# A change to a kernel

A Trainium2 kernel in raw Bass. Each change is traced through the code before it is run; then its result is given, and at the end why.

## The kernel

This version passes the check below. Parts that the changes do not touch are left out, as marked.

~~~python
from contextlib import ExitStack
import concourse.bass as bass
from concourse import mybir
F32 = mybir.dt.float32
F32R = mybir.dt.float32r
ALU = mybir.AluOpType
ACT = mybir.ActivationFunctionType
AX = mybir.AxisListType
P = 128
BANK = 512
BLOCK_TILES = [2, 3, 3]
# ... lines 12 to 17 stand in the diff
H_LAG = 3
H_RING = 4
W_RING = 2
EPS = 1e-5
STEPS = ["u_copy", "project", "gate", "residual", "stats", "normalize", "turn", "split", "logits", "shift",
         "compare", "exp", "rank", "weights", "pick", "share", "turn_r", "copy_r"]
POST_ATTENTION = dict(zip(STEPS, [3, 5, 5, 6, 7, 9, 12, 13, 14, 15, 16, 17, 17, 18, 19, 20, 23, 24]))
POST_EXPERTS = dict(zip(STEPS, [2, 4, 5, 6, 7, 9, 12, 13, 14, 15, 16, 18, 18, 20, 22, 23, 25, 26]))
def attention_experts(nc, x, ctx, g_xattn, g_ffn, wq, bq, wk, bk, wv, bv, w1, b1, w2, b2, wr, br, out):
    _, NTOK, D = x.shape
    _, NKEY, C = ctx.shape
    HID = wq.shape[1]
    E, _, H = w1.shape
    NT = NTOK // P
    FULL = NKEY // P
    TAIL = NKEY - FULL * P
# ... lines 34 to 40 stand in the diff
    SPAN = SPAN_TILES * P
    SCALE = float(HID) ** -0.5
# ... lines 43 to 46 left out
    xv = x.rearrange("a (p t) d -> p (a t) d", t=NT)
    outv = out.rearrange("a (p t) d -> p (a t) d", t=NT)
# ... lines 49 to 66 stand in the diff
    with ExitStack() as stack:
        def sb(name, shape, dt=F32):
            return stack.enter_context(nc.sbuf_tensor(name, shape, dt))
        def sem(name):
            return stack.enter_context(nc.semaphore(name))
# ... lines 72 to 74 left out
        ctxT_hi = sb("ctxT_hi", [P, NC * P], F32R)
        ctxT_lo = sb("ctxT_lo", [P, NC * P], F32R)
        ch = ctx_hi[:, :].rearrange("p (j c) -> p j c", c=CA)
# ... lines 78 to 82 left out
        w_raw = sb("w_raw", [P, W_RING, 2, H])
        ident = sb("ident", [P, P])
# ... lines 85 to 88 left out
        NROW = E * HC + E
        rows = sb("rows", [NROW, P])
        cols = sb("cols", [P, NROW])
# ... lines 92 to 94 left out
        gates = sb("gates", [P, 2])
        tanh_g = sb("tanh_g", [P, 2])
# ... lines 97 to 100 left out
        stats = sb("stats", [P, 2, NT, 6])
        mv = sb("mv", [P, 2, NT, 2])
        veps = sb("veps", [P, 2, NT])
        rstd = sb("rstd", [P, 2, NT])
# ... lines 105 to 118 stand in the diff
        xT_hi = sb("xT_hi", [P, NTOK], F32R)
        xT_lo = sb("xT_lo", [P, NTOK], F32R)
# ... lines 121 to 126 left out
        rank = sb("rank", [P, NT, E])
# ... lines 128 to 133 left out
        rT = sb("rT", [E, NTOK])
        r_b = sb("r_b", [P, 2, SPAN])
# ... lines 136 to 141 stand in the diff
        MPAIR = ps[:, 4:6, :]
        UB = [ps[:, 6, :], ps[:, 7, :]]
        small_in, x_in, w_consts_in = sem("small_in"), sem("x_in"), sem("w_consts_in")
        ctx_in = [sem(f"ctx_in{g}") for g in range(NG)]
        w_in = [sem(f"w_in{r}") for r in range(W_RING)]
        out_done = sem("out_done")
        ident_ready, pad_zeroed, ones_ready, earlier_ready, pool_step = sem("ident_ready"), sem("pad_zeroed"), sem("ones_ready"), sem("earlier_ready"), sem("pool_step")
        column_ready = sem("column_ready")
        small_turned, small_copied, tanh_ready = sem("small_turned"), sem("small_copied"), sem("tanh_ready")
# ... lines 151 to 160 stand in the diff
        w_hi_ready, w_lo_ready = sem("w_hi_ready"), sem("w_lo_ready")
        h_made, h_ready, h_lo_ready, h_used = sem("h_made"), sem("h_ready"), sem("h_lo_ready"), sem("h_used")
        r_stored, y_scaled, y_added = sem("r_stored"), sem("y_scaled"), sem("y_added")
        r_b_in = [sem("r_b_in0"), sem("r_b_in1")]
        sum_turned, y_turned, result_ready = sem("sum_turned"), sem("y_turned"), sem("result_ready")
        dve_step = sem("dve_step")
        def width(b):
# ... lines 168 to 180 stand in the diff
            return slice(k * SPAN_TILES, (k + 1) * SPAN_TILES)
        END_PARTS = 2
        END_TILES = SPAN_TILES // END_PARTS
        def last_tiles(part):
            start = (SPANS - 1) * SPAN_TILES + part * END_TILES
# ... lines 186 to 193 stand in the diff
            return buf[:, slot, 0:len(chunks) * n].rearrange("p (k n) -> p k n", n=n)
        def hid(buf, u):
# ... lines 196 to 198 left out
        def _(sync):
# ... lines 200 to 208 left out
            sync.dma_start(wv_sb[0:C, 0:HID], wv).then_inc(w_consts_in, 16)
            sync.dma_start(wv_sb[C:CA, 0:HID], bv.rearrange("(a h) -> a h", a=1)).then_inc(w_consts_in, 16)
            sync.dma_start(wr_sb[:, :], wr).then_inc(w_consts_in, 16)
            sync.dma_start(br_sb[:, :], br.rearrange("(a e) -> a e", a=1).partition_broadcast(P)).then_inc(w_consts_in, 16)
            sync.dma_start(gates[:, 0:1], g_xattn.rearrange("(a e) -> a e", a=1).partition_broadcast(P)).then_inc(w_consts_in, 16)
# ... lines 214 to 219 stand in the diff
                slot, landed = w_raw[:, e % W_RING, :, :], w_in[e % W_RING]
                sync.dma_start(slot[:, 0, :], w1[e]).then_inc(landed, 16)
# ... lines 222 to 239 left out
        def _(pool):
            steps = [0]
            def step(ins):
                steps[0] += 1
                ins.then_inc(pool_step, 1)
                pool.wait_ge(pool_step, steps[0])
# ... lines 246 to 261 left out
            step(nc.gpsimd.memset(ch[:, FULL, C:CA].bitcast(F32), 0.0))
            nc.gpsimd.memset(ch[0:TAIL, FULL, C:CA].bitcast(F32), 1.0).then_inc(ones_ready, 1)
# ... lines 264 to 283 stand in the diff
            pool.wait_ge(column_ready, 1)
            step(nc.gpsimd.memset(earlier[:, :, :], 1.0))
# ... lines 286 to 310 left out
        def _(act):
# ... lines 312 to 316 left out
            def copy_ctxT(g):
                js = group_chunks(g)
                w = len(js) * P
                rows_ = CA if g + 1 < NG else C
                act.wait_ge(ctx_turned, g + 1)
                if g == 0:
# ... lines 323 to 332 stand in the diff
                nc.scalar.copy(ch[:, js[0]:js[-1] + 1, 0:C], raw[:, js[0]:js[-1] + 1, :]).then_inc(ctx_hi_ready, 1)
            def copy_x(b):
                act.wait_ge(x_turned, b + 1)
                nc.scalar.copy(xT[:, span(b)], UB[0][:, 0:width(b)]).then_inc(x_copied, 1)
            def copy_q(b):
                act.wait_ge(q_made, b + 1)
                nc.scalar.activation(qT[:, 0:width(b)], UB[1][:, 0:width(b)], ACT.Identity,
# ... lines 340 to 348 stand in the diff
            copy_qk(0)
            copy_ctxT(1)
            for g in range(NG):
                for b in range(1, NB):
                    for name, copy in (("turn", copy_x), ("q", copy_q), ("qk", copy_qk)):
                        if Q_STEPS[b, name] == g:
# ... lines 355 to 399 stand in the diff
                    act.wait_ge(h_made, u + 1)
                    if u >= H_RING:
# ... lines 402 to 413 stand in the diff
        def _(dve):
            steps = [0]
            def step(ins):
                steps[0] += 1
                ins.then_inc(dve_step, 1)
                dve.wait_ge(dve_step, steps[0])
# ... lines 420 to 428 left out
            def normalize(which, b):
                dve.wait_ge(rstd_ready, which * NB + b + 1)
                for t in range(FIRST_TILE[b], FIRST_TILE[b] + BLOCK_TILES[b]):
                    last = nc.vector.tensor_scalar(norm[:, t, :], tok[:, t, :], mv[:, which, t, 0:1],
                                                   rstd[:, which, t:t + 1], ALU.subtract, ALU.mult)
# ... lines 434 to 454 stand in the diff
            statistics(0, 0)
            normalize(0, 0)
            for b in range(1, NB):
                statistics(0, b)
                normalize(0, b)
# ... lines 460 to 495 stand in the diff
                                                 br_sb[:, :].unsqueeze(1).to_broadcast([P, nt, E]), ALU.add))
                    step(nc.vector.tensor_reduce(lmax[:, ts], lg[:, ts, :], AX.X, ALU.max))
# ... lines 498 to 509 stand in the diff
                                                 ALU.mult))
# ... lines 511 to 559 stand in the diff
                if part == 0:
# ... lines 561 to 573 left out
            for k in range(SPANS):
                for i in range(FU):
# ... lines 576 to 582 left out
                    nc.vector.tensor_tensor(hid(ex_lo, u), hid(ex, u), hid(ex_hi, u).bitcast(F32),
                                            ALU.subtract).then_inc(h_lo_ready, 1)
# ... lines 585 to 587 left out
                        scale_output(k - 1, E - 1)
# ... lines 589 to 595 stand in the diff
                ts = half_tiles(SPANS - 1)
# ... lines 597 to 607 left out
        def _(pe):
# ... lines 609 to 611 left out
            def turn_ctx(g, part, parts):
                js = group_chunks(g)
                size = -(-len(js) // parts)
                if part == 0:
                    pe.wait_ge(ctx_in[g], 16 if js[-1] < FULL else 32)
                    if g >= 2:
                        pe.wait_ge(ctxT_f_ready, g - 1)
                for k in range(part * size, min((part + 1) * size, len(js))):
                    ins = nc.tensor.transpose(flat(SPAIR[g % 2])[0:C, k * P:(k + 1) * P], raw[:, js[k], :], ident[:, :])
                    if k == len(js) - 1:
                        ins.then_inc(ctx_turned, 1)
# ... lines 623 to 627 left out
            def make_q(b):
                pe.wait_ge(small_copied, 1)
                pe.wait_ge(x_copied, b + 1)
                nc.tensor.matmul(UB[1][:, 0:width(b)], wq_sb[:, :], xT[:, span(b)], start=True, stop=True).then_inc(q_made, 1)
            def make_qk(b):
# ... lines 633 to 661 stand in the diff
                        pe.wait_ge(qk_copied, b)
                        turn_x(0, b, UB[0])
                    if Q_STEPS[b, "q"] == g:
# ... lines 665 to 758 stand in the diff
                    pe.wait_ge(w_lo_ready, i // HC + 1)
# ... lines 760 to 785 left out
            def turn_expert(e, tiles_, bank, done):
                for t in tiles_:
                    at = (t - tiles_[0]) * P
                    last = nc.tensor.transpose(bank[:, at:at + P], y_r[:, e % 2, t * P:(t + 1) * P], ident[:, :])
                last.then_inc(done, 1)
            for v in range(SPANS * FU + H_LAG):
                k, i = divmod(v, FU)
# ... lines 793 to 799 stand in the diff
                    turn_sum(SPANS - 1, E - 2, UB[1])
# ... lines 801 to 831 left out
~~~

## The check

Each version is built for the chip and then run in the instruction-level simulator with its race detector on. The run must end, and the outputs must be finite and agree with the reference within bounds. A version can fail by a data race, a semaphore race, a deadlock, NaN or inf, wrong values, a read of memory that it has not written, or a refusal by the build. The simulator fills memory that was never written with NaN and refuses most reads of bytes that still belong to an earlier tile.

## Change 1, to the kernel above

~~~diff
--- before.py
+++ after.py
@@ -12,6 +12,9 @@
 NB = len(BLOCK_TILES)
 FIRST_TILE = [sum(BLOCK_TILES[:b]) for b in range(NB)]
 SPANS = 2
+PASS_BLOCK = [0, 0, 1, 2]
+NP = len(PASS_BLOCK)
+FIRST_GROUPS = 3
 TRANSPOSE_GROUP = 8
 LAG = 2
 P_RING = 3
@@ -34,7 +37,11 @@
     NC = FULL + 1
     CA = C + 1
     NG = -(-NC // TRANSPOSE_GROUP)
-    UNITS = -(-NC // 2)
+    CUT = FIRST_GROUPS * TRANSPOSE_GROUP
+    PASS_CHUNKS = [range(0, CUT), range(CUT, NC)] + [range(NC)] * (NP - 2)
+    UNITS = [-(-len(c) // 2) for c in PASS_CHUNKS]
+    FIRST_UNIT = [sum(UNITS[:p]) for p in range(NP + 1)]
+    EXTRA = BLOCK_TILES[0]
     HC = H // P
     FU = E * HC
     SPAN_TILES = NT // SPANS
@@ -49,18 +56,31 @@
     ctxv = ctx[0, 0:FULL * P, :].rearrange("(p j) c -> p j c", j=FULL)
     def group_chunks(g):
         return range(g * TRANSPOSE_GROUP, min((g + 1) * TRANSPOSE_GROUP, NC))
-    def unit_chunks(i):
-        return range(2 * i, min(2 * i + 2, NC))
+    def unit_chunks(p, i):
+        return PASS_CHUNKS[p][2 * i:2 * i + 2]
+    def first_column_tile(p):
+        return NT if p == 1 else FIRST_TILE[PASS_BLOCK[p]]
+    def pass_slots(p):
+        first, end = PASS_CHUNKS[p][0] * P, min((PASS_CHUNKS[p][-1] + 1) * P, NKEY)
+        return [(t, key, min(BANK, end - key), w) for w, key in enumerate(range(first, end, BANK))
+                for t in range(BLOCK_TILES[PASS_BLOCK[p]])]
+    SLOTS = [pass_slots(p) for p in range(NP)]
+    SLOTS_BEFORE = [sum(len(s) for s in SLOTS[:p]) for p in range(NP)]
     NMAX = -(-NKEY // BANK)
-    SLOTS = [[(t, w * BANK, min(BANK, NKEY - w * BANK), w) for w in range(NMAX) for t in range(n)]
-             for n in BLOCK_TILES]
-    SLOTS_BEFORE = [sum(len(s) for s in SLOTS[:b]) for b in range(NB)]
-    MAX_ROW_UNIT = UNITS - 2
-    def slots_at(b, i):
-        if b + 1 == NB or i >= MAX_ROW_UNIT - 2:
-            return []
-        n = len(SLOTS[b + 1])
-        return range(i * n // (MAX_ROW_UNIT - 2), (i + 1) * n // (MAX_ROW_UNIT - 2))
+    EARLY_SLOTS = 6
+    MAX_DONE = {1: (0, 4), 2: (1, UNITS[1] - 3), 3: (2, UNITS[2] - 3)}
+    SLOT_PLAN = {}
+    for r, begin in ((1, 0), (2, FIRST_UNIT[0] + 6), (3, FIRST_UNIT[2])):
+        last_unit = FIRST_UNIT[MAX_DONE[r][0]] + MAX_DONE[r][1] - (1 if r > 1 else 0)
+        todo = range(EARLY_SLOTS if r == 1 else 0, len(SLOTS[r]))
+        room = last_unit - begin + 1
+        for n in range(room):
+            SLOT_PLAN.setdefault(begin + n, []).extend(
+                (r, s) for s in todo[n * len(todo) // room:(n + 1) * len(todo) // room])
+    def slots_at(u):
+        return SLOT_PLAN.get(u, [])
+    def completed_at(p, i):
+        return [r for r in MAX_DONE if MAX_DONE[r] == (p, i)]
     def split_unit(e):
         last_chunk = ((e + 1) * H - 1) // C
         return last_chunk // 2
@@ -105,14 +125,17 @@
         xT = sb("xT", [P, NTOK])
         qT = sb("qT", [P, MAXN])
         q_f = sb("q_f", [CA, NTOK])
-        q_hi = sb("q_hi", [CA, NTOK], F32R)
-        q_lo = sb("q_lo", [C, NTOK], F32R)
-        pmax = sb("pmax", [P, NT, NMAX])
-        nmax = sb("nmax", [P, NT])
+        q_hi = sb("q_hi", [CA, NTOK + EXTRA * P], F32R)
+        q_lo = sb("q_lo", [CA, NTOK + EXTRA * P], F32R)
+        pmax = sb("pmax", [P, NT + EXTRA, NMAX])
+        nmax = sb("nmax", [P, NT + EXTRA])
+        least = sb("least", [P, EXTRA])
+        to_larger = sb("to_larger", [P, 2, EXTRA])
+        weigh = sb("weigh", [P, 2, EXTRA])
+        held = sb("held", [P, EXTRA, HID + 1])
         ex = sb("ex", [P, P_RING, 2 * MAXN])
         ex_hi = sb("ex_hi", [P, P_RING, 2 * MAXN], F32R)
         ex_lo = sb("ex_lo", [P, P_RING, 2 * MAXN], F32R)
-        ctxT_f = ex[:, :, :].rearrange("p r n -> p (r n)")
         u_sb = sb("u_sb", [CA, MAXN])
         rsum = sb("rsum", [P, NT])
         gsum = sb("gsum", [P, NT])
@@ -136,6 +159,9 @@
         y_r = sb("y_r", [P, 2, SPAN])
         acc = sb("acc", [P, NTOK])
         result = norm
+        ctxT_f = [w_raw[:, 0, :, :].rearrange("p k n -> p (k n)"), w_raw[:, 1, :, :].rearrange("p k n -> p (k n)"),
+                  acc, y_r[:, :, :].rearrange("p k n -> p (k n)"), r_b[:, :, :].rearrange("p k n -> p (k n)")]
+        assert min(2 * H, NTOK, 2 * SPAN) >= TRANSPOSE_GROUP * P and W_RING == 2
         r_dram = nc.dram_tensor("routing", [E, NTOK], F32).ap()
         ps = stack.enter_context(nc.psum_tensor("ps", [P, 8, BANK], F32))
         SPAIR = [ps[:, 0:2, :], ps[:, 2:4, :]]
@@ -151,10 +177,12 @@
         rows_turned, rows_copied, psum_ones = sem("rows_turned"), sem("rows_copied"), sem("psum_ones")
         var_ready, rstd_ready, norm_ready = sem("var_ready"), sem("rstd_ready"), sem("norm_ready")
         x_turned, x_copied = sem("x_turned"), sem("x_copied")
+        q_hi_ready, q_again_ready = sem("q_hi_ready"), sem("q_again_ready")
         q_made, q_copied, qk_made, qk_copied, q_lo_ready = sem("q_made"), sem("q_copied"), sem("qk_made"), sem("qk_copied"), sem("q_lo_ready")
         ctx_turned, ctxT_hi_ready, ctxT_f_ready, ctxT_lo_ready = sem("ctx_turned"), sem("ctxT_hi_ready"), sem("ctxT_f_ready"), sem("ctxT_lo_ready")
         ctx_hi_ready, ctx_lo_ready = sem("ctx_hi_ready"), sem("ctx_lo_ready")
         max_scores, max_reduced, nmax_ready, max_row, row_ready = sem("max_scores"), sem("max_reduced"), sem("nmax_ready"), sem("max_row"), sem("row_ready")
+        to_larger_ready, weigh_ready, held_ready = sem("to_larger_ready"), sem("weigh_ready"), sem("held_ready")
         scores_ready, ex_ready, lo_ready, ex_used = sem("scores_ready"), sem("ex_ready"), sem("lo_ready"), sem("ex_used")
         u_copied, projected, resid_ready, logits_ready, soft_in, exp_ready = sem("u_copied"), sem("projected"), sem("resid_ready"), sem("logits_ready"), sem("soft_in"), sem("exp_ready")
         xT_lo_ready, routed_ready, r_turned, r_copied = sem("xT_lo_ready"), sem("routed_ready"), sem("r_turned"), sem("r_copied")
@@ -168,13 +196,16 @@
             return BLOCK_TILES[b] * P
         def tiles(b):
             return slice(FIRST_TILE[b], FIRST_TILE[b] + BLOCK_TILES[b])
+        def columns(p):
+            start = first_column_tile(p) * P
+            return slice(start, start + width(PASS_BLOCK[p]))
         def span(b):
             return slice(FIRST_TILE[b] * P, (FIRST_TILE[b] + BLOCK_TILES[b]) * P)
         Q_STEPS = {(b, step): 3 * (b - 1) + k for b in range(1, NB) for k, step in enumerate(("turn", "q", "qk"))}
         assert max(Q_STEPS.values()) < NG
         def flat(pair):
             return pair.rearrange("p k n -> p (k n)")
-        assert POST_ATTENTION["copy_r"] < UNITS
+        assert POST_ATTENTION["copy_r"] < UNITS[2] and POST_ATTENTION["gate"] < UNITS[1]
         TURN_UNIT = 8
         assert POST_EXPERTS["copy_r"] < FU
         def half_tiles(k):
@@ -186,8 +217,10 @@
             return slice(start, start + END_TILES)
         def half(k):
             return slice(k * SPAN, (k + 1) * SPAN)
-        def step_at(b, i, name):
-            return (POST_ATTENTION if b < NB - 1 else POST_EXPERTS)[name] == i
+        def step_at(p, i, name):
+            if p == 0 and name not in ("u_copy", "project", "gate"):
+                return False
+            return (POST_ATTENTION if p < NP - 1 else POST_EXPERTS)[name] == i
         def bank_of_hidden(u):
             return ps[:, u % 4, :]
         def ex_pair(buf, slot, chunks, n):
@@ -214,6 +247,7 @@
             sync.dma_start(gates[:, 1:2], g_ffn.rearrange("(a e) -> a e", a=1).partition_broadcast(P)).then_inc(w_consts_in, 16)
             sync.dma_start(rows[0:E * HC, :], b1.rearrange("e (c p) -> (e c) p", p=P)).then_inc(w_consts_in, 16)
             sync.dma_start(rows[E * HC:NROW, :], b2).then_inc(w_consts_in, 16)
+            sync.wait_ge(ctxT_lo_ready, W_RING)
             for e in range(E):
                 if e >= W_RING:
                     sync.wait_ge(w_lo_ready, e - W_RING + 1)
@@ -264,20 +298,29 @@
             pool.wait_ge(ones_ready, 1)
             for b in range(1, NB):
                 inverse_deviation(b)
-            for g in range(NG):
+            def split_ctxT(g):
                 js = group_chunks(g)
                 w = len(js) * P
                 pool.wait_ge(ctxT_f_ready, g + 1)
-                nc.gpsimd.tensor_tensor(ctxT_lo[0:C, js[0] * P:js[0] * P + w],
-                                        ctxT_f[0:C, g % 2 * TRANSPOSE_GROUP * P:g % 2 * TRANSPOSE_GROUP * P + w],
+                nc.gpsimd.tensor_tensor(ctxT_lo[0:C, js[0] * P:js[0] * P + w], ctxT_f[g % len(ctxT_f)][0:C, 0:w],
                                         ctxT_hi[0:C, js[0] * P:js[0] * P + w].bitcast(F32),
                                         ALU.subtract).then_inc(ctxT_lo_ready, 1)
-            for g in range(NG):
+            def split_ctx(g):
                 js = group_chunks(g)
                 pool.wait_ge(ctx_hi_ready, g + 1)
                 nc.gpsimd.tensor_tensor(cl[:, js[0]:js[-1] + 1, :], raw[:, js[0]:js[-1] + 1, :],
                                         ch[:, js[0]:js[-1] + 1, 0:C].bitcast(F32),
                                         ALU.subtract).then_inc(ctx_lo_ready, 1)
+            AHEAD = 3
+            for g in range(NG + AHEAD):
+                if g < NG:
+                    split_ctxT(g)
+                if g == AHEAD:
+                    pool.wait_ge(qk_copied, 1)
+                    nc.gpsimd.tensor_tensor(q_lo[0:C, columns(1)], q_f[0:C, span(0)],
+                                            q_hi[0:C, columns(1)].bitcast(F32), ALU.subtract).then_inc(q_again_ready, 1)
+                if g >= AHEAD:
+                    split_ctx(g - AHEAD)
             pool.wait_ge(ctx_lo_ready, NG)
             step(nc.gpsimd.memset(wv_sb[:, HID:HID + 1], 0.0))
             nc.gpsimd.memset(wv_sb[C:CA, HID:HID + 1], 1.0).then_inc(column_ready, 1)
@@ -323,10 +366,9 @@
                     act.wait_ge(psum_ones, 1)
                 nc.scalar.copy(ctxT_hi[0:rows_, js[0] * P:js[0] * P + w],
                                flat(SPAIR[g % 2])[0:rows_, 0:w]).then_inc(ctxT_hi_ready, 1)
-                if g >= 2:
-                    act.wait_ge(ctxT_lo_ready, g - 1)
-                half = g % 2 * TRANSPOSE_GROUP * P
-                nc.scalar.copy(ctxT_f[0:C, half:half + w], flat(SPAIR[g % 2])[0:C, 0:w]).then_inc(ctxT_f_ready, 1)
+                if g >= len(ctxT_f):
+                    act.wait_ge(ctxT_lo_ready, g - len(ctxT_f) + 1)
+                nc.scalar.copy(ctxT_f[g % len(ctxT_f)][0:C, 0:w], flat(SPAIR[g % 2])[0:C, 0:w]).then_inc(ctxT_f_ready, 1)
             def copy_ctx(g):
                 js = group_chunks(g)
                 act.wait_ge(ctx_in[g], 16 if js[-1] < FULL else 32)
@@ -340,9 +382,11 @@
                                      bias=bq_sb[:, :]).then_inc(q_copied, 1)
             def copy_qk(b):
                 act.wait_ge(qk_made, b + 1)
-                nc.scalar.activation(q_f[:, span(b)], UB[0][0:CA, 0:width(b)], ACT.Copy, scale=SCALE)
-                nc.scalar.activation(q_hi[:, span(b)], UB[0][0:CA, 0:width(b)], ACT.Copy,
-                                     scale=SCALE).then_inc(qk_copied, 1)
+                qk = UB[0][0:CA, 0:width(b)]
+                nc.scalar.activation(q_hi[:, span(b)], qk, ACT.Copy, scale=SCALE).then_inc(q_hi_ready, 1)
+                if b == 0:
+                    nc.scalar.activation(q_hi[:, columns(1)], qk, ACT.Copy, scale=SCALE)
+                nc.scalar.activation(q_f[:, span(b)], qk, ACT.Copy, scale=SCALE).then_inc(qk_copied, 1)
             copy_x(0)
             copy_ctxT(0)
             copy_q(0)
@@ -355,45 +399,51 @@
                             copy(b)
                 if g + 2 < NG:
                     copy_ctxT(g + 2)
-            for g in range(NG):
-                copy_ctx(g)
-            act.wait_ge(w_consts_in, 8 * 16)
-            nc.scalar.activation(tanh_g[:, :], gates[:, :], ACT.Tanh).then_inc(tanh_ready, 1)
-            act.wait_ge(rows_turned, 1)
-            nc.scalar.copy(cols[:, :], UB[1][:, 0:NROW]).then_inc(rows_copied, 1)
-            def post(b, i):
+            CTX_UNIT = {g: max(TRANSPOSE_GROUP // 2 * g - 6, 0) for g in range(NG)}
+            def post(p, i):
+                b = PASS_BLOCK[p]
                 n = width(b)
-                if step_at(b, i, "u_copy"):
-                    act.wait_ge(ex_used, (b + 1) * UNITS)
-                    nc.scalar.copy(u_sb[:, 0:n], UB[b % 2][0:CA, 0:n]).then_inc(u_copied, 1)
-                if step_at(b, i, "turn"):
+                if step_at(p, i, "u_copy"):
+                    act.wait_ge(ex_used, FIRST_UNIT[p + 1])
+                    nc.scalar.copy(u_sb[:, 0:n], UB[p % 2][0:CA, 0:n]).then_inc(u_copied, 1)
+                if step_at(p, i, "turn"):
                     act.wait_ge(x_turned, NB + b + 1)
-                    nc.scalar.copy(xT[:, span(b)], UB[b % 2][:, 0:n])
-                    nc.scalar.copy(xT_hi[:, span(b)], UB[b % 2][:, 0:n]).then_inc(x_copied, 1)
-                if step_at(b, i, "exp"):
+                    nc.scalar.copy(xT[:, span(b)], UB[p % 2][:, 0:n])
+                    nc.scalar.copy(xT_hi[:, span(b)], UB[p % 2][:, 0:n]).then_inc(x_copied, 1)
+                if step_at(p, i, "exp"):
                     act.wait_ge(soft_in, b + 1)
                     nc.scalar.activation(le[:, tiles(b), :], ld[:, tiles(b), :], ACT.Exp).then_inc(exp_ready, 1)
-                if step_at(b, i, "copy_r"):
+                if step_at(p, i, "copy_r"):
                     act.wait_ge(r_turned, b + 1)
-                    nc.scalar.copy(rT[:, span(b)], UB[b % 2][0:E, 0:n]).then_inc(r_copied, 1)
+                    nc.scalar.copy(rT[:, span(b)], UB[p % 2][0:E, 0:n]).then_inc(r_copied, 1)
                     act.wait_ge(r_copied, b + 1)
                     act.dma_start(r_dram[:, span(b)], rT[:, span(b)]).then_inc(r_stored, 16)
-            for b in range(NB):
-                n = width(b)
-                for i in range(UNITS):
-                    u = b * UNITS + i
-                    js = unit_chunks(i)
+            for p in range(NP):
+                n = width(PASS_BLOCK[p])
+                for i in range(UNITS[p]):
+                    u = FIRST_UNIT[p] + i
+                    js = unit_chunks(p, i)
+                    for g in range(NG):
+                        if CTX_UNIT[g] == u:
+                            copy_ctx(g)
                     act.wait_ge(scores_ready, u + 1)
-                    if u == 0:
-                        act.wait_ge(ctxT_lo_ready, NG)
                     if u >= P_RING:
                         act.wait_ge(ex_used, u - P_RING + 1)
                         act.wait_ge(lo_ready, u - P_RING + 1)
                     scores = SPAIR[u % 2][:, 0:len(js), 0:n]
                     nc.scalar.activation(ex_pair(ex, u % P_RING, js, n), scores, ACT.Exp)
                     nc.scalar.activation(ex_pair(ex_hi, u % P_RING, js, n), scores, ACT.Exp).then_inc(ex_ready, 1)
-                    if b:
-                        post(b - 1, i)
+                    if u == 1:
+                        act.wait_ge(rows_turned, 1)
+                        nc.scalar.copy(cols[:, :], UB[1][:, 0:NROW]).then_inc(rows_copied, 1)
+                    if u == UNITS[0] - 1:
+                        act.wait_ge(w_consts_in, 8 * 16)
+                        nc.scalar.activation(tanh_g[:, :], gates[:, :], ACT.Tanh).then_inc(tanh_ready, 1)
+                    if p == 1 and i == 1:
+                        act.wait_ge(to_larger_ready, 1)
+                        nc.scalar.activation(weigh[:, :, :], to_larger[:, :, :], ACT.Exp).then_inc(weigh_ready, 1)
+                    if p:
+                        post(p - 1, i)
             for k in range(SPANS):
                 for i in range(FU):
                     u = k * FU + i
@@ -402,12 +452,12 @@
                         act.wait_ge(h_used, u - H_RING + 1)
                         act.wait_ge(h_lo_ready, u - H_RING + 1)
                     else:
-                        act.wait_ge(ex_used, NB * UNITS)
+                        act.wait_ge(ex_used, FIRST_UNIT[NP])
                     src = bank_of_hidden(u)[:, 0:SPAN]
                     nc.scalar.activation(hid(ex, u), src, ACT.Relu, bias=cols[:, i:i + 1])
                     nc.scalar.activation(hid(ex_hi, u), src, ACT.Relu, bias=cols[:, i:i + 1]).then_inc(h_ready, 1)
                     if k == 0:
-                        post(NB - 1, u)
+                        post(NP - 1, u)
             act.wait_ge(result_ready, SPANS - 1 + END_PARTS)
             act.dma_start(outv[:, last_tiles(1), :], result[:, last_tiles(1), :]).then_inc(out_done, 16)
         @block.vector
@@ -434,21 +484,39 @@
                 last.then_inc(norm_ready, 1)
             def split_q(b):
                 dve.wait_ge(qk_copied, b + 1)
-                nc.vector.tensor_tensor(q_lo[:, span(b)], q_f[0:C, span(b)], q_hi[0:C, span(b)].bitcast(F32),
+                nc.vector.tensor_tensor(q_lo[0:C, span(b)], q_f[0:C, span(b)], q_hi[0:C, span(b)].bitcast(F32),
                                         ALU.subtract).then_inc(q_lo_ready, 1)
-            def reduce_max(b, s):
-                t, _, w, place = SLOTS[b][s]
-                dve.wait_ge(max_scores, SLOTS_BEFORE[b] + s + 1)
-                nc.vector.tensor_reduce(pmax[:, FIRST_TILE[b] + t, place:place + 1], MPAIR[:, s % 2, 0:w], AX.X,
+            def reduce_max(p, s):
+                t, _, w, place = SLOTS[p][s]
+                order = SLOTS_BEFORE[p] + s
+                dve.wait_ge(max_scores, order + 1)
+                ct = first_column_tile(p) + t
+                nc.vector.tensor_reduce(pmax[:, ct, place:place + 1], MPAIR[:, order % 2, 0:w], AX.X,
                                         ALU.max).then_inc(max_reduced, 1)
-            def finish_max(b):
-                dve.wait_ge(max_reduced, SLOTS_BEFORE[b] + len(SLOTS[b]))
-                nc.vector.tensor_reduce(nmax[:, tiles(b)], pmax[:, tiles(b), :], AX.X, ALU.max,
+            def finish_max(p):
+                dve.wait_ge(max_reduced, SLOTS_BEFORE[p] + len(SLOTS[p]))
+                ct = slice(first_column_tile(p), first_column_tile(p) + BLOCK_TILES[PASS_BLOCK[p]])
+                nc.vector.tensor_reduce(nmax[:, ct], pmax[:, ct, 0:SLOTS[p][-1][3] + 1], AX.X, ALU.max,
                                         negate=True).then_inc(nmax_ready, 1)
-            def row_max(b):
-                dve.wait_ge(max_row, b + 1)
-                nc.vector.tensor_tensor(q_hi[C:CA, span(b)], MPAIR[C:CA, 0, 0:width(b)], q_f[C:CA, span(b)],
-                                        ALU.add).then_inc(row_ready, 1)
+            def row_max(p):
+                b = PASS_BLOCK[p]
+                dve.wait_ge(max_row, p + 1)
+                row, bias = MPAIR[C:CA, 0, 0:width(b)], q_f[C:CA, span(b)]
+                if b:
+                    nc.vector.tensor_tensor(q_hi[C:CA, columns(p)], row, bias, ALU.add).then_inc(row_ready, 1)
+                else:
+                    whole = u_sb[C:CA, 0:width(b)]
+                    step(nc.vector.tensor_tensor(whole, row, bias, ALU.add))
+                    step(nc.vector.tensor_copy(q_hi[C:CA, columns(p)], whole))
+                    nc.vector.tensor_tensor(q_lo[C:CA, columns(p)], whole, q_hi[C:CA, columns(p)].bitcast(F32),
+                                            ALU.subtract).then_inc(row_ready, 1)
+            def compare_maxima():
+                dve.wait_ge(nmax_ready, 2)
+                ct = [slice(first_column_tile(p), first_column_tile(p) + EXTRA) for p in (0, 1)]
+                step(nc.vector.tensor_tensor(least[:, :], nmax[:, ct[0]], nmax[:, ct[1]], ALU.min))
+                nc.vector.tensor_tensor(to_larger[:, 0, :], least[:, :], nmax[:, ct[0]], ALU.subtract)
+                nc.vector.tensor_tensor(to_larger[:, 1, :], least[:, :], nmax[:, ct[1]],
+                                        ALU.subtract).then_inc(to_larger_ready, 1)
             nc.vector.memset(flat(SPAIR[0])[C:CA, :], 1.0)
             nc.vector.memset(flat(SPAIR[1])[C:CA, :], 1.0).then_inc(psum_ones, 1)
             dve.wait_ge(x_in, 16)
@@ -460,36 +528,53 @@
             split_q(0)
             for s in range(len(SLOTS[0])):
                 reduce_max(0, s)
+            for s in range(EARLY_SLOTS):
+                reduce_max(1, s)
             finish_max(0)
             row_max(0)
-            for b in range(1, NB):
-                split_q(b)
-            def post(b, i):
+            def post(p, i):
+                b = PASS_BLOCK[p]
                 n, ts = width(b), tiles(b)
                 nt = BLOCK_TILES[b]
-                bank = UB[b % 2]
+                bank = UB[p % 2]
                 proj = bank[:, 0:nt * (HID + 1)].rearrange("p (t h) -> p t h", h=HID + 1)
-                if step_at(b, i, "gate"):
-                    dve.wait_ge(projected, b + 1)
+                if b == 0 and not step_at(p, i, "gate"):
+                    proj = held
+                if step_at(p, i, "gate"):
+                    dve.wait_ge(projected, p + 1)
+                    if b == 0:
+                        dve.wait_ge(weigh_ready, 1)
+                        for t in range(nt):
+                            if p == 0:
+                                last = nc.vector.tensor_scalar(held[:, t, :], proj[:, t, :], weigh[:, 0, t:t + 1],
+                                                               None, ALU.mult)
+                            else:
+                                last = nc.vector.scalar_tensor_tensor(out=held[:, t, :], in0=proj[:, t, :],
+                                                                      scalar=weigh[:, 1, t:t + 1], in1=held[:, t, :],
+                                                                      op0=ALU.mult, op1=ALU.add)
+                        last.then_inc(held_ready, 1)
+                        dve.wait_ge(held_ready, p + 1)
+                        proj = held
+                if step_at(p, i, "gate") and p > 0:
                     step(nc.vector.reciprocal(rsum[:, ts], proj[:, :, HID]))
                     dve.wait_ge(tanh_ready, 1)
                     step(nc.vector.tensor_scalar(gsum[:, ts], rsum[:, ts], tanh_g[:, 0:1], None, ALU.mult))
-                if step_at(b, i, "residual"):
+                if step_at(p, i, "residual"):
                     for t in range(nt):
                         ft = FIRST_TILE[b] + t
                         last = nc.vector.scalar_tensor_tensor(out=tok[:, ft, :], in0=proj[:, t, 0:HID],
                                                               scalar=gsum[:, ft:ft + 1], in1=tok[:, ft, :],
                                                               op0=ALU.mult, op1=ALU.add)
                     step(last)
-                if step_at(b, i, "stats"):
+                if step_at(p, i, "stats"):
                     statistics(1, b)
-                if step_at(b, i, "normalize"):
+                if step_at(p, i, "normalize"):
                     normalize(1, b)
-                if step_at(b, i, "split"):
+                if step_at(p, i, "split"):
                     dve.wait_ge(x_copied, NB + b + 1)
                     nc.vector.tensor_tensor(xT_lo[:, span(b)], xT[:, span(b)], xT_hi[:, span(b)].bitcast(F32),
                                             ALU.subtract).then_inc(xT_lo_ready, 1)
-                if step_at(b, i, "shift"):
+                if step_at(p, i, "shift"):
                     dve.wait_ge(logits_ready, b + 1)
                     dve.wait_ge(w_consts_in, 8 * 16)
                     step(nc.vector.tensor_tensor(lg[:, ts, :], bank[:, 0:nt * E].rearrange("p (t e) -> p t e", e=E),
@@ -498,12 +583,12 @@
                     nc.vector.tensor_tensor(ld[:, ts, :], lg[:, ts, :],
                                             lmax[:, ts].unsqueeze(2).to_broadcast([P, nt, E]),
                                             ALU.subtract).then_inc(soft_in, 1)
-                if step_at(b, i, "compare"):
+                if step_at(p, i, "compare"):
                     own = lg[:, ts, :].unsqueeze(3).to_broadcast([P, nt, E, E])
                     other = lg[:, ts, :].unsqueeze(2).to_broadcast([P, nt, E, E])
                     nc.vector.tensor_tensor(cmp_gt[:, 0:nt, :, :], other, own, ALU.is_gt)
                     step(nc.vector.tensor_tensor(cmp_eq[:, 0:nt, :, :], other, own, ALU.is_equal))
-                if step_at(b, i, "rank"):
+                if step_at(p, i, "rank"):
                     dve.wait_ge(earlier_ready, 1)
                     step(nc.vector.tensor_tensor(cmp_eq[:, 0:nt, :, :], cmp_eq[:, 0:nt, :, :],
                                                  earlier[:, :, :].unsqueeze(1).to_broadcast([P, nt, E, E]),
@@ -511,49 +596,52 @@
                     step(nc.vector.tensor_tensor(cmp_gt[:, 0:nt, :, :], cmp_gt[:, 0:nt, :, :],
                                                  cmp_eq[:, 0:nt, :, :], ALU.add))
                     nc.vector.tensor_reduce(rank[:, ts, :], cmp_gt[:, 0:nt, :, :], AX.X, ALU.add)
-                if step_at(b, i, "weights"):
+                if step_at(p, i, "weights"):
                     dve.wait_ge(exp_ready, b + 1)
                     step(nc.vector.tensor_reduce(esum[:, ts], le[:, ts, :], AX.X, ALU.add))
                     step(nc.vector.reciprocal(einv[:, ts], esum[:, ts]))
                     step(nc.vector.tensor_tensor(le[:, ts, :], le[:, ts, :],
                                                  einv[:, ts].unsqueeze(2).to_broadcast([P, nt, E]), ALU.mult))
-                if step_at(b, i, "pick"):
+                if step_at(p, i, "pick"):
                     step(nc.vector.scalar_tensor_tensor(out=picked[:, ts, :], in0=rank[:, ts, :], scalar=2.0,
                                                         in1=le[:, ts, :], op0=ALU.is_lt, op1=ALU.mult))
                     step(nc.vector.tensor_reduce(psumw[:, ts], picked[:, ts, :], AX.X, ALU.add))
                     step(nc.vector.reciprocal(pinv[:, ts], psumw[:, ts]))
-                if step_at(b, i, "share"):
+                if step_at(p, i, "share"):
                     nc.vector.tensor_tensor(routed[:, ts, :], picked[:, ts, :],
                                             pinv[:, ts].unsqueeze(2).to_broadcast([P, nt, E]),
                                             ALU.mult).then_inc(routed_ready, 1)
             def round_weights(e):
-                dve.wait_ge(ex_used, (NB - 1) * UNITS + split_unit(e) + 1)
+                dve.wait_ge(ex_used, FIRST_UNIT[NP - 1] + split_unit(e) + 1)
                 dve.wait_ge(w_in[e % W_RING], 32 * (e // W_RING + 1))
                 nc.vector.tensor_copy(w1_hi[:, e * H:(e + 1) * H], w_raw[:, e % W_RING, 0, :])
                 nc.vector.tensor_copy(w2_hi[:, e, :, :].rearrange("p c d -> p (c d)"),
                                       w_raw[:, e % W_RING, 1, :]).then_inc(w_hi_ready, 1)
-            for b in range(NB):
-                n = width(b)
-                for i in range(UNITS):
-                    u = b * UNITS + i
-                    js = unit_chunks(i)
-                    for s in slots_at(b, i):
-                        reduce_max(b + 1, s)
+            for p in range(NP):
+                n = width(PASS_BLOCK[p])
+                for i in range(UNITS[p]):
+                    u = FIRST_UNIT[p] + i
+                    for r, s in slots_at(u):
+                        reduce_max(r, s)
                     dve.wait_ge(ex_ready, u + 1)
                     if u >= P_RING:
                         dve.wait_ge(ex_used, u - P_RING + 1)
-                    m = len(js) * n
+                    m = len(unit_chunks(p, i)) * n
                     nc.vector.tensor_tensor(ex_lo[:, u % P_RING, 0:m], ex[:, u % P_RING, 0:m],
                                             ex_hi[:, u % P_RING, 0:m].bitcast(F32), ALU.subtract).then_inc(lo_ready, 1)
                     for e in range(E):
-                        if b == NB - 1 and i == min(split_unit(e) + LAG + 2, UNITS - 1):
+                        if p == NP - 1 and i == min(split_unit(e) + LAG + 2, UNITS[p] - 1):
                             round_weights(e)
-                    if b + 1 < NB and i == MAX_ROW_UNIT - 1:
-                        finish_max(b + 1)
-                    if b + 1 < NB and i == MAX_ROW_UNIT:
-                        row_max(b + 1)
-                    if b:
-                        post(b - 1, i)
+                    for r in completed_at(p, i):
+                        finish_max(r)
+                    for r in completed_at(p, i - 1):
+                        row_max(r)
+                        if r == 1:
+                            compare_maxima()
+                    if i == UNITS[p] // 2 and p < NB - 1:
+                        split_q(p + 1)
+                    if p:
+                        post(p - 1, i)
             def scale_output(k, e, part=0, parts=1):
                 w = SPAN // parts
                 cut = slice(part * w, (part + 1) * w)
@@ -589,7 +677,7 @@
                     if i == TURN_UNIT and k > 0:
                         finish_span(k - 1)
                     if k == 0:
-                        post(NB - 1, u)
+                        post(NP - 1, u)
             for piece, base in enumerate((tok, result)):
                 dve.wait_ge(sum_turned, piece + 1)
                 src = UB[1 - piece][:, 0:SPAN].rearrange("p (t d) -> p t d", d=P)
@@ -633,29 +721,35 @@
                 pe.wait_ge(q_copied, b + 1)
                 nc.tensor.matmul(UB[0][0:CA, 0:width(b)], wkT[:, :], qT[:, 0:width(b)], start=True,
                                  stop=True).then_inc(qk_made, 1)
-            def score_for_max(b, s):
-                t, key, w, place = SLOTS[b][s]
-                ft = FIRST_TILE[b] + t
-                if s >= 2:
-                    pe.wait_ge(max_reduced, SLOTS_BEFORE[b] + s - 1)
-                elif b:
-                    pe.wait_ge(row_ready, b)
-                nc.tensor.matmul(MPAIR[:, s % 2, 0:w], q_hi[:, ft * P:(ft + 1) * P], ctxT_hi[0:CA, key:key + w],
+            rows_turned_so_far = [0]
+            def score_for_max(p, s):
+                t, key, w, place = SLOTS[p][s]
+                ct = first_column_tile(p) + t
+                order = SLOTS_BEFORE[p] + s
+                if order >= 2:
+                    pe.wait_ge(max_reduced, order - 1)
+                if rows_turned_so_far[0]:
+                    pe.wait_ge(row_ready, rows_turned_so_far[0])
+                nc.tensor.matmul(MPAIR[:, order % 2, 0:w], q_hi[:, ct * P:(ct + 1) * P], ctxT_hi[0:CA, key:key + w],
                                  start=True, stop=True).then_inc(max_scores, 1)
-            def turn_max(b):
-                pe.wait_ge(nmax_ready, b + 1)
-                for t in range(BLOCK_TILES[b]):
-                    ft = FIRST_TILE[b] + t
-                    last = nc.tensor.matmul(MPAIR[C:CA, 0, t * P:(t + 1) * P], nmax[:, ft:ft + 1], ident[:, :],
+            def turn_max(p):
+                pe.wait_ge(nmax_ready, p + 1)
+                if p == 0:
+                    pe.wait_ge(max_reduced, SLOTS_BEFORE[1] + EARLY_SLOTS)
+                for t in range(BLOCK_TILES[PASS_BLOCK[p]]):
+                    ct = first_column_tile(p) + t
+                    last = nc.tensor.matmul(MPAIR[C:CA, 0, t * P:(t + 1) * P], nmax[:, ct:ct + 1], ident[:, :],
                                             start=True, stop=True)
                 last.then_inc(max_row, 1)
+                rows_turned_so_far[0] = p + 1
             turn_x(0, 0, UB[0])
             turn_ctx(0, 0, 1)
             make_q(0)
             make_qk(0)
             turn_ctx(1, 0, 1)
-            pe.wait_ge(qk_copied, 1)
+            pe.wait_ge(q_hi_ready, 1)
             per_group = TRANSPOSE_GROUP * P // BANK * BLOCK_TILES[0]
+            early = [(0, s) for s in range(len(SLOTS[0]))] + [(1, s) for s in range(EARLY_SLOTS)]
             for g in range(NG):
                 for b in range(1, NB):
                     if Q_STEPS[b, "turn"] == g:
@@ -665,94 +759,104 @@
                         make_q(b)
                     if Q_STEPS[b, "qk"] == g:
                         make_qk(b)
-                pe.wait_ge(ctxT_hi_ready, g + 1)
-                if g == NG - 1:
-                    pe.wait_ge(ones_ready, 1)
-                for s in range(g * per_group, min((g + 1) * per_group, len(SLOTS[0]))):
-                    score_for_max(0, s)
-                    part = s - g * per_group
+                mine = early[g * per_group:(g + 1) * per_group]
+                if mine:
+                    pe.wait_ge(ctxT_hi_ready, g + 1)
+                for part, (p, s) in enumerate(mine):
+                    score_for_max(p, s)
                     if g + 2 < NG:
-                        turn_ctx(g + 2, part, per_group)
+                        turn_ctx(g + 2, part, len(mine))
+                if not mine and g + 2 < NG:
+                    turn_ctx(g + 2, 0, 1)
             pe.wait_ge(w_consts_in, 8 * 16)
             pe.wait_ge(qk_copied, NB)
             nc.tensor.transpose(UB[1][:, 0:NROW], rows[:, :], ident[0:NROW, 0:NROW]).then_inc(rows_turned, 1)
             turn_max(0)
-            def scores(b, i):
-                u = b * UNITS + i
+            pe.wait_ge(ctxT_hi_ready, NG)
+            pe.wait_ge(ones_ready, 1)
+            def scores(p, i):
+                b, u = PASS_BLOCK[p], FIRST_UNIT[p] + i
                 n = width(b)
                 if i == 0:
-                    pe.wait_ge(row_ready, b + 1)
+                    pe.wait_ge(row_ready, p + 1)
                     pe.wait_ge(q_lo_ready, b + 1)
+                    if p == 1:
+                        pe.wait_ge(q_again_ready, 1)
                 if b == 0:
-                    pe.wait_ge(ctxT_lo_ready, unit_chunks(i)[-1] // TRANSPOSE_GROUP + 1)
+                    pe.wait_ge(ctxT_lo_ready, unit_chunks(p, i)[-1] // TRANSPOSE_GROUP + 1)
                 if u < 2:
                     pe.wait_ge(ctxT_f_ready, NG)
                 if u >= 2:
                     pe.wait_ge(ex_ready, u - 1)
-                for k, j in enumerate(unit_chunks(i)):
+                rows_ = CA if b == 0 else C
+                for k, j in enumerate(unit_chunks(p, i)):
                     dst = SPAIR[u % 2][:, k, 0:n]
                     keys = slice(j * P, (j + 1) * P)
-                    nc.tensor.matmul(dst, ctxT_hi[0:CA, keys], q_hi[:, span(b)], start=True, stop=False)
-                    nc.tensor.matmul(dst, ctxT_hi[0:C, keys], q_lo[:, span(b)], start=False, stop=False)
-                    last = nc.tensor.matmul(dst, ctxT_lo[0:C, keys], q_hi[0:C, span(b)], start=False, stop=True)
+                    nc.tensor.matmul(dst, ctxT_hi[0:CA, keys], q_hi[:, columns(p)], start=True, stop=False)
+                    nc.tensor.matmul(dst, ctxT_hi[0:rows_, keys], q_lo[0:rows_, columns(p)], start=False, stop=False)
+                    last = nc.tensor.matmul(dst, ctxT_lo[0:C, keys], q_hi[0:C, columns(p)], start=False, stop=True)
                 last.then_inc(scores_ready, 1)
-            def values(b, i):
-                u = b * UNITS + i
+            def values(p, i):
+                b, u = PASS_BLOCK[p], FIRST_UNIT[p] + i
                 n = width(b)
-                js = unit_chunks(i)
-                dst = UB[b % 2]
+                js = unit_chunks(p, i)
+                dst = UB[p % 2]
                 pe.wait_ge(lo_ready, u + 1)
                 if b == 0:
-                    g = js[-1] // TRANSPOSE_GROUP
-                    pe.wait_ge(ctx_lo_ready, g + 1)
-                if i == 0 and b >= 2:
-                    pe.wait_ge(r_copied, b - 1)
-                if i == 0 and b == 1:
+                    pe.wait_ge(ctx_lo_ready, js[-1] // TRANSPOSE_GROUP + 1)
+                if i == 0 and p == 1:
                     pe.wait_ge(rows_copied, 1)
+                if i == 0 and p == 2:
+                    pe.wait_ge(held_ready, 1)
+                if i == 0 and p >= 3:
+                    pe.wait_ge(r_copied, PASS_BLOCK[p - 2] + 1)
                 for k, j in enumerate(js):
+                    first, stop = j == PASS_CHUNKS[p][0], j == PASS_CHUNKS[p][-1]
                     hi = ex_hi[:, u % P_RING, k * n:(k + 1) * n]
                     lo = ex_lo[:, u % P_RING, k * n:(k + 1) * n]
-                    nc.tensor.matmul(dst[0:CA, 0:n], ch[:, j, :], hi, start=(j == 0), stop=False)
+                    nc.tensor.matmul(dst[0:CA, 0:n], ch[:, j, :], hi, start=first, stop=False)
                     nc.tensor.matmul(dst[0:C, 0:n], cl[:, j, :], hi, start=False, stop=False)
-                    last = nc.tensor.matmul(dst[0:CA, 0:n], ch[:, j, :], lo, start=False, stop=(j == NC - 1))
+                    last = nc.tensor.matmul(dst[0:CA, 0:n], ch[:, j, :], lo, start=False, stop=stop)
                 last.then_inc(ex_used, 1)
-            def post(b, i):
+            def post(p, i):
+                b = PASS_BLOCK[p]
                 n, nt = width(b), BLOCK_TILES[b]
-                bank = UB[b % 2]
-                if step_at(b, i, "project"):
-                    pe.wait_ge(u_copied, b + 1)
+                bank = UB[p % 2]
+                if step_at(p, i, "project"):
+                    pe.wait_ge(u_copied, p + 1)
                     pe.wait_ge(column_ready, 1)
                     for t in range(nt):
                         last = nc.tensor.matmul(bank[:, t * (HID + 1):(t + 1) * (HID + 1)], u_sb[:, t * P:(t + 1) * P],
                                                 wv_sb[:, :], start=True, stop=True)
                     last.then_inc(projected, 1)
-                if step_at(b, i, "turn"):
+                if step_at(p, i, "turn"):
                     turn_x(1, b, bank)
-                if step_at(b, i, "logits"):
+                if step_at(p, i, "logits"):
                     pe.wait_ge(x_copied, NB + b + 1)
                     for t in range(nt):
                         ft = FIRST_TILE[b] + t
                         last = nc.tensor.matmul(bank[:, t * E:(t + 1) * E], xT[:, ft * P:(ft + 1) * P], wr_sb[:, :],
                                                 start=True, stop=True)
                     last.then_inc(logits_ready, 1)
-                if step_at(b, i, "turn_r"):
+                if step_at(p, i, "turn_r"):
                     pe.wait_ge(routed_ready, b + 1)
                     for t in range(nt):
                         last = nc.tensor.transpose(bank[0:E, t * P:(t + 1) * P], routed[:, FIRST_TILE[b] + t, :],
                                                    ident[:, :])
                     last.then_inc(r_turned, 1)
-            for v in range(NB * UNITS + LAG):
-                b, i = divmod(v, UNITS)
-                if b < NB:
-                    scores(b, i)
-                    for s in slots_at(b, i):
-                        score_for_max(b + 1, s)
-                    if b + 1 < NB and i == MAX_ROW_UNIT:
-                        turn_max(b + 1)
-                    if b:
-                        post(b - 1, i)
+            units = [(p, i) for p in range(NP) for i in range(UNITS[p])]
+            for v in range(len(units) + LAG):
+                if v < len(units):
+                    p, i = units[v]
+                    scores(p, i)
+                    for r, s in slots_at(v):
+                        score_for_max(r, s)
+                    for r in completed_at(p, i - 1):
+                        turn_max(r)
+                    if p:
+                        post(p - 1, i)
                 if v >= LAG:
-                    values(*divmod(v - LAG, UNITS))
+                    values(*units[v - LAG])
             def hidden(k, i):
                 u = k * FU + i
                 if k == 0 and i % HC == 0:
@@ -793,7 +897,7 @@
                 if k < SPANS:
                     hidden(k, i)
                     if k == 0:
-                        post(NB - 1, i)
+                        post(NP - 1, i)
                     if k > 0 and i == TURN_UNIT:
                         turn_sum(k - 1, E, UB[0])
                 if v == SPANS * FU - 1:
~~~

### Trace

1. Hunks in order.
- Constants: `PASS_BLOCK`, `FIRST_GROUPS = 3`; block 0 is cut into two passes.
- Helpers: `CUT`, `PASS_CHUNKS`, `UNITS`, `SLOTS`, `MAX_DONE`, `SLOT_PLAN`.
- SBUF: wider `q_hi`, `q_lo`, `pmax`, `nmax`; new `least`, `to_larger`, `weigh`, `held`. `ctxT_f` becomes five buffers laid over `w_raw` slots 0 and 1, `acc`, `y_r`, `r_b`.
- Semaphores: `q_hi_ready`, `q_again_ready`, `to_larger_ready`, `weigh_ready`, `held_ready`.
- Sync: `sync.wait_ge(ctxT_lo_ready, W_RING)` before the weight loads.
- Pool: `split_ctxT` and `split_ctx` interleaved, plus a second q_lo.
- ACT: ring of five in `copy_ctxT`, reordered `copy_qk`, `copy_ctx` moved into the units, the weighing exp.
- DVE: passes, `row_max` with a low part, `compare_maxima`, `held`.
- PE: early max slots, pass-based scores, values and post.

2. Sizes. NTOK is 8 * 128 = 1024, so SPAN = 512 and EXTRA = 2. `assert max(Q_STEPS.values()) < NG` has maximum 3*1+2 = 5, so NG >= 6. The unit assert `POST_ATTENTION["copy_r"] < UNITS[2]` needs UNITS[2] >= 25, so NC >= 49 and NG >= 7. The exact NKEY is not printed. Pass 0 has 24 chunks, 12 units and 6*2 = 12 slots.

3. Early slots: are the operands there? `per_group` = 1024/512*2 = 4. `early` has 12+6 = 18 entries: groups 0 to 3 take four each, group 4 takes two. Slots (1,0) to (1,3) use keys 3072 to 4095, which is group 3; (1,4) and (1,5) start at 4096, group 4. The wait `ctxT_hi_ready, g + 1` matches. The `q_hi[:, columns(1)]` copy precedes the `qk_copied` increment on ACT's FIFO queue, and PE waits `qk_copied, b` = 1 at g = 0 before `turn_x`. That covers both the new columns and the reuse of UB[0].

4. MPAIR handover. Orders 0 to 17 alternate banks 4 and 5, each from order 2 waiting `max_reduced, order - 1`. `turn_max(0)` waits `nmax_ready` 1 and `max_reduced` 12+6 = 18. Later max scores wait `row_ready` at `rows_turned_so_far[0]`. `turn_max(1)` falls at unit 5; the plan for r = 1 ends at unit 4 and r = 2 begins at 18. This handover is guarded.

5. Does `row_max` touch `u_sb` while it is live? `row_max(1)` runs on DVE at unit 5. ACT's first `u_copy` waits `ex_used` 12, which needs PE values that follow `lo_ready` of later DVE instructions. Its three chained operations are separated by `step`. It reads one PSUM input only, at partition C. `q_lo` row C is written for both passes of block 0 before `row_ready`, and `rows_` = C for the other blocks, so no unwritten row is read.

6. Now the laid-over `ctxT_f`. Entry 0 is `w_raw[:, 0, :, :]`, entry 1 is `w_raw[:, 1, :, :]`. `copy_ctxT(g)` writes `ctxT_f[g % len(ctxT_f)]`, with length 5:
- g = 0: w_raw slot 0; g = 1: slot 1; g = 2, 3, 4: `acc`, `y_r`, `r_b`.
- g = 5: slot 0 again; g = 6: slot 1 again.
Before the write at g = 5, ACT waits `ctx_turned` 6 and `ctxT_lo_ready, g - len(ctxT_f) + 1` = 1. Group 5 exists because NG >= 6.

7. Who else writes slot 0? Sync: `sync.wait_ge(ctxT_lo_ready, W_RING)` with W_RING = 2, then for e = 0 `sync.dma_start(slot[:, 0, :], w1[e])` with slot = `w_raw[:, 0, :, :]`. Value 2 is reached when Pool has done groups 0 and 1. That releases the DMA after the first use of slots 0 and 1 only. Groups 5 and 6 still have to put their fp32 transposes there, and Pool must read them back in `split_ctxT(5)` and `split_ctxT(6)`.

8. Does anything else order the w1[0] load against the group 5 copy? ACT does not wait on `w_in` there, and Sync waits for nothing between value 2 and the first load. Pool's `split_ctxT(5)` waits `ctxT_f_ready` 6 only. The `w_consts_in` loads sit earlier on Sync's queue and say nothing about groups 5 and 6. PE's turn of group 5 waits `ctx_in[5]` and `ctxT_f_ready` 4. None of those orders this pair. A DMA write of 128 partitions and an ACT write of partitions 0 to C-1 in the same bytes are therefore unordered, and so are the DMA write and Pool's read. Even a load finished before group 5 would leave expert 0's weights overwritten, since `round_weights(0)` reads `w_raw` much later.

9. Could the loads be held back by the `w_lo_ready` wait? It applies only when `e >= W_RING`; e = 0 and e = 1 are free. The suspicion stands.

10. Does a deadlock come first? Pool issues `split_ctxT` 0 to 3, then `split_ctx(0)` waits `ctx_hi_ready` 1, which ACT gives only at u = 0, after every `copy_ctxT`. ACT's last copy needs `ctxT_lo_ready` of NG-5, and Pool gives 4, so NG up to 9 proceeds. NG is not printed; a hang would need NC above 72. The race needs only group 5, whose copy requires value 1, so it is met either way.

11. Remaining places. UB[0] in pass 2 waits `held_ready` 1, UB[1] in pass 1 waits `rows_copied`, and pass 3 waits `r_copied` 1. `weigh` = exp(own maximum minus larger maximum), at most 1, and `held` sums both passes with the ones column, so the merge is right. `scalar_tensor_tensor` takes one PSUM input. The SBUF growth is about 2 KiB for `q_hi` and `q_lo` plus `held`; the total cannot be formed. The old `ex` alias is gone, so dropping ACT's wait on `ctxT_lo_ready, NG` costs nothing.

12. Weighing. The pass split and the merge hold. The wait of 2 covers the first turn of a five-deep ring, while the ring comes back to `w_raw` at groups 5 and 6. The Trainium skill's DMA page says that a DMA's data has landed once the full increment of its completion semaphore has arrived, and no semaphore joins these accesses. With the race detector on, the overlap should be reported during the context transposes, before any wrong expert weight reaches an output. The forecast is a data race on `w_raw`.

Verdict before the run: it fails with a data race (chance of passing: 4 in 100).

### Result

The version failed with a data race.

~~~text
RaceCondition: Single-core race (core 0)
WRITE(w_raw) without proper synchronization with prior op WRITE(w_raw) that updates w_in0 to 16, but this WRITE only waited on w_in0 >= 0. The prior op is SDMA packets on HWDGE queue of SP (qSPDynamicHW) engines 0,1,2,3,4,5,6,7,8,9,10,11,12,13,14,15 (#19 on engine 0).
Prior Instruction I-73 :  SP DMACopy wait:S[ctxT_lo_ready]>=2 out=[dt.float32@w_raw_set:[[2048, 128], [1, 512]]] in=[dt.float32@in_L0_ffn_W1_dram_set:[[512, 128], [1, 512]]] queue=qSPDynamicHW mode=Copy oob_is_err=True cce_op=AluOpType.bypass single_packet=False ant_dge_precooked=True  update:S[w_in0]+=16
Current Instruction I-317 : ACT TensorCopy wait:S[ctxT_lo_ready]>=1 out=[dt.float32@w_raw_set:[[2048, 96], [1, 1024]]] in=[dt.float32@ps_set+1024:[[4096, 96], [1, 1024]]]  update:S[ctxT_f_ready]++1
~~~

## Trying a fix

Steps 7 and 8 found this: I-73, SP's `w1[0]` load, waits `ctxT_lo_ready` >= 2 and writes `w_raw`; I-317 is ACT's copy of group 5 into slot 0, waiting >= 1. The load must follow the last turn of the five-deep ring, including slot 1 at group 6.

~~~diff
--- before.py
+++ after.py
@@ -248,5 +248,5 @@
             sync.dma_start(rows[0:E * HC, :], b1.rearrange("e (c p) -> (e c) p", p=P)).then_inc(w_consts_in, 16)
             sync.dma_start(rows[E * HC:NROW, :], b2).then_inc(w_consts_in, 16)
-            sync.wait_ge(ctxT_lo_ready, W_RING)
+            sync.wait_ge(ctxT_lo_ready, NG)
             for e in range(E):
                 if e >= W_RING:
~~~

At count `NG` Pool has read every turned group, so both weight slots are free. Those splits need no weight load; the constants they could depend on are queued earlier. One older risk remains: `project` at unit 17 waits `column_ready`, which needs every `copy_ctx`. Group 6 is copied at unit 18 before its scores wait, but group 7 at unit 22 would deadlock. SBUF space makes seven groups likely, so a pass is expected. Chance of passing: 84 in 100.

The patched version passed the check.

The pass confirms that the wait at `NG` removes the race and brings no hang in this shape; the patched version was not run on a chip. The patch cures the fault and gives up the overlap of both first weight loads with the later context splits. At seven groups slot 0 alone could be released at 6. The forecast's "SBUF space makes seven groups likely" leans on left-out allocations; the lines that issue the context loads, which the splits also need, are left out too.

## Why change 1 failed

The rule that decides is that a DMA on SP's queue is ordered against another engine's work only by semaphores, its own completion included. It comes from the Trainium skill's DMA page, and the message applies it. Before the change these bytes were protected by having one use: `ctxT_f` lay over `ex`, and `w_raw` held only weights.

A chip would be exposed too (not run). Staged context over loaded weights gives expert 0 wrong weights, and weights over staged context spoil `ctxT_lo`.

The trace in hindsight. The forecast before the first run was right, and steps 6 to 8 decided it. Two points of the trace are false. Step 4 says "r = 2 begins at 18", but the plan uses `FIRST_UNIT[0] + 6`, and `FIRST_UNIT[0]` is the empty sum 0, so it begins at 6. The handover still holds: `turn_max(1)` falls at unit 5, and the score at unit 6 waits `row_ready` 2. Step 10's "NG up to 9 proceeds" leaves out `column_ready`. PE waits for it in `project` at unit 17, Pool gives it after all of `split_ctx`, and ACT would copy group 7 only at unit 22. Eight groups (`NC` above 56, not above 72) would hang, so with step 2's lower bound of 7 the pass of the patched version puts NG at 7. The merge of the two passes that step 11 accepted also stands in that version.

To carry over. When a staging ring is laid over buffers that a DMA later fills, check that the DMA's wait covers the last turn of the ring over those bytes, not just the first.
